# A change to a kernel

A Trainium2 kernel in raw Bass. Each change is traced through the code before it is run; then its result is given, and at the end why.

## The inputs

From the reference program:

~~~python
kernel_name = 'mk_macaron_d1_jaxref_r8_70c780'
~~~

The reference program's inputs, by name, type and shape:

~~~text
L0_attn_x: float32 [4, 1024, 128]
L0_attn_Wq: float32 [128, 128]
L0_attn_bq: float32 [128]
L0_attn_Wk: float32 [128, 128]
L0_attn_bk: float32 [128]
L0_attn_Wv: float32 [128, 128]
L0_attn_bv: float32 [128]
L0_attn_Wp: float32 [128, 128]
L0_attn_bp: float32 [128]
L0_ffn_wqkv: float32 [2, 128, 1536]
L0_ffn_q_scale: float32 [2, 64]
L0_ffn_k_scale: float32 [2, 64]
L0_ffn_wo: float32 [2, 512, 128]
L0_ffn_ln_g: float32 [2, 128]
L0_ffn_ln_b: float32 [2, 128]
L0_ffn_w1: float32 [2, 128, 682]
L0_ffn_b1: float32 [2, 682]
L0_ffn_w2: float32 [2, 341, 128]
L0_ffn_b2: float32 [2, 128]
~~~

## The kernel

This version passes the check below. Parts that the changes do not touch are left out, as marked.

~~~python
from contextlib import ExitStack
import numpy as np
import concourse.bass as bass
from concourse import mybir
FP32 = mybir.dt.float32
BF16 = mybir.dt.bfloat16
ALU = mybir.AluOpType
ACT = mybir.ActivationFunctionType
AX = mybir.AxisListType
P = 128
B, T, C = 4, 1024, 128
NT = T // P
LAYERS = 2
FH, FD, WIN = 8, 64, 64
PAIRS = FH // 2
INNER = FH * FD
# ... lines 17 to 34 left out
def rotary_tables():
    half = np.arange(0, FD, 2, dtype=np.float32)
# ... lines 37 to 83 left out
class LayerNorm:
# ... lines 85 to 125 left out
    def vector(self, dve):
        nc, m, N = self.nc, self.m, B * T // 512
        for n in range(N):
            dve.wait_ge(self.rstd_ready, n + 1)
            nc.vector.tensor_tensor(self.dst(n), m.bank[n % 4][:, :], self.rstd[:, n % 2, :], ALU.mult).then_inc(self.normed, 1)
# ... lines 131 to 144 left out
def setup_phase(nc, m, a, dst, binary, small_in, aw_in):
    ctx = ExitStack()
    with ctx:
        def sb(name, shape, dt=FP32):
            return ctx.enter_context(nc.sbuf_tensor(name, shape, dt))
        def sem(name):
            return semaphore(nc, m, ctx, name)
# ... lines 152 to 158 left out
        zeroed = sem("su_zeroed")
        x_in = sem("su_x_in")
        c_in = sem("su_c_in")
        w_in = sem("su_w_in")
        qkv_in = sem("su_qkv_in")
        t_in = sem("su_t_in")
        binary_out = sem("su_binary_out")
        summed, signs, scaled, turned, weights = (sem(f"su_{s}") for s in ("summed", "signs", "scaled", "turned", "weights"))
# ... lines 167 to 169 left out
        ready = sem("su_ready")
        x_tr = sem("su_x_tr")
        x_ev = sem("su_x_ev")
        bias_mm = sem("su_bias_mm")
        bias_done = sem("su_bias_done")
        tables = sem("su_tables")
# ... lines 176 to 181 left out
        def _(sp):
# ... lines 183 to 186 left out
            sp.wait_ge(zeroed, 1)
# ... lines 188 to 203 left out
        def _(pool):
# ... lines 205 to 208 left out
            nc.gpsimd.memset(m.mean_ones[:, :], 1.0 / C).then_inc(zeroed, 1)
            for i, name in enumerate(("Wq", "Wk", "Wv", "Wp")):
                pool.dma_start(w[:, i, :], a["L0_attn_" + name]).then_inc(aw_in, 16)
            pool.wait_ge(zeroed, 1)
# ... lines 213 to 220 left out
        def _(act):
            for q, name in enumerate(("L0_ffn_q_scale", "L0_ffn_k_scale")):
                rows = a[name].rearrange("(a l) d -> a l d", a=1)
                act.dma_start(scales[:, 0, :, q, :], rows.broadcast_to([P, LAYERS, FD])).then_inc(t_in, 16)
                for h in range(2):
                    o = 32 * h
                    act.dma_start(scales[:, 1, :, q, 32 - o:64 - o],
                                  rows[:, :, o:o + 32].broadcast_to([P, LAYERS, 32])).then_inc(t_in, 16)
            act.dma_start(base[:, :, :, :, :], a["rot"].rearrange("a p t q d -> p a t q d")).then_inc(t_in, 16)
# ... lines 230 to 233 left out
        def _(dve):
# ... lines 235 to 239 left out
            for n in range(B * NT // 4):
                dve.wait_ge(x_tr, n + 1)
                nc.vector.tensor_copy(m.X[:, n * 512:(n + 1) * 512], m.bank[n % 4][:, :]).then_inc(x_ev, 1)
# ... lines 243 to 256 left out
            for l in range(LAYERS):
                for k in range(2):
                    nc.vector.tensor_tensor(
                        m.tab[:, (l * 2 + k) * NT:(l * 2 + k + 1) * NT, :], base[:, k, :, :, :].rearrange("p t q d -> p t (q d)"),
                        scales[:, k, l, :, :].rearrange("p q d -> p (q d)").unsqueeze(1).broadcast_to([P, NT, 2 * FD]),
                        ALU.mult)
            dve.wait_ge(bias_mm, 1)
            dve.wait_ge(small_in, 16 * small_total)
            nc.vector.tensor_tensor(m.b1_all[:, :, :], m.bank[7][0:HC, 0:LAYERS * 2 * CH].rearrange("p (l k) -> p l k", l=LAYERS),
                                    b1_raw[:, :, :], ALU.add)
            for l in range(LAYERS):
                last = nc.vector.tensor_scalar(m.w_all[:, l, 512:512 + 2 * CH * HC], m.w_all[:, l, 512:512 + 2 * CH * HC],
                                               ln_g[:, l:l + 1], None, ALU.mult)
            last.then_inc(tables, 1)
        @block.tensor
        def _(pe):
            pe.wait_ge(ready, 1)
            for n in range(B * NT // 4):
# ... lines 275 to 278 left out
                for i in range(4):
                    last = nc.tensor.transpose(m.bank[n % 4][:, i * P:(i + 1) * P], x_rows[:, 4 * n + i, :], m.ident[:, :])
                last.then_inc(x_tr, 1)
            pe.wait_ge(x_ev, B * NT // 4)
            pe.wait_ge(zeroed, 1)
            norm.tensor(pe)
            pe.wait_ge(scaled, 1)
            for i in range(4):
                last = nc.tensor.transpose(m.bank[6][:, i * P:(i + 1) * P], w[:, i, :], m.ident[:, :])
# ... lines 288 to 296 left out
def ffn_phase(nc, m, name):
    ctx = ExitStack()
    with ctx:
        def sb(n, shape, dt=FP32):
            return ctx.enter_context(nc.sbuf_tensor(f"{name}_{n}", shape, dt))
        def sem(n):
            return semaphore(nc, m, ctx, f"{name}_{n}")
        hT = sb("hT", [P, B, P])
        rot = [sb(f"rot{b}", [P, 2 * INNER]) for b in range(B)]
        rot2 = [sb(f"rot2{i}", [P, 2 * INNER]) for i in range(2)]
        sq = [sb(f"sq{i}", [P, 2 * INNER]) for i in range(2)]
        ss = sb("ss", [P, B, 2 * FH])
        ssc = sb("ssc", [P, B, 2 * FH])
        log_ss = sb("log_ss", [P, B, 2 * FH])
        rnorm = sb("rnorm", [P, B, 2 * FH])
# ... lines 312 to 321 stand in the diff
        hn = sb("hn", [P, B * P])
        u = sb("u", [HC, CH, B * P])
        zeroed, x1_zero, x1_before, sums_seen = (sem(s) for s in ("zeroed", "x1_zero", "x1_before", "sums_seen"))
        ht_staged = [sem(f"ht_staged{i}") for i in range(2)]
        kprev_done, vprev_done, vmix_done = ([sem(f"{s}{b}") for b in range(B)]
# ... lines 327 to 338 stand in the diff
         lv_ready, rstd_ready, hn_ready, w2_ready, out_done) = [sem(s) for s in per_it]
        a_ready, g_ready, gelu_done, u_ready = sem("a_ready"), sem("g_ready"), sem("gelu_done"), sem("u_ready")
        block = ctx.enter_context(nc.Block())
        qk_pair = m.psum[:, 0:2, :]
        def pair(b):
            return m.psum[:, 2 + 2 * (b % 2):4 + 2 * (b % 2), :]
        V_BANK = A_BANK = m.bank[6]
# ... lines 346 to 348 left out
        class Tile:
            def __init__(self, l, t, it):
                self.l, self.t, self.it = l, t, it
                self.later = (t + NT - 1) // NT
            def cur(self, b):
                return self.it * B + (B + b + 1)
            def prev(self, b):
                return self.it * B + (b + 1)
            def now(self):
                return self.it + 2
            def before(self):
                return self.it + 1
            def chunk(self, k):
                return self.it * CH + (k + 1)
            def copied(self, copies=1):
                return self.it * (16 * copies) + 16 * copies
        def tile(it):
            return Tile(it // NT, it % NT, it)
        def turns(engine, turn, before_layer=None):
            turn(None, None, tile(0))
            turn(tile(0), None, tile(1))
            for l in range(LAYERS):
                last = l == LAYERS - 1
                if before_layer is not None:
                    before_layer(l)
                with engine.Fori(0, NT - 2 if last else NT) as t:
                    def ahead(k):
                        it = t + (l * NT + k)
                        return Tile(l, t + k, it) if last else Tile(it // NT, it % NT, it)
                    turn(ahead(1), Tile(l, t, t + l * NT), ahead(2))
            turn(tile(LAYERS * NT - 1), tile(LAYERS * NT - 2), None)
# ... lines 380 to 386 stand in the diff
            def project_qk(n, b):
                pe.wait_ge(ht_staged[b // 2], n.copied(2))
                pe.wait_ge(rot_done, n.cur(b) - 1)
                pe.wait_ge(sq_ready, n.cur(b) - 1)
                for i in range(2):
                    last = nc.tensor.matmul(qk_pair[:, i, :], hT[:, b, :],
                                            m.wqkv[:, bass.ds(n.l, 1), i * INNER:(i + 1) * INNER].rearrange("p a n -> p (a n)"),
                                            start=True, stop=True)
                last.then_inc(qk_ready, 1)
            def project_v(n, b):
                pe.wait_ge(v_evicted, n.cur(b) - 1)
                nc.tensor.matmul(V_BANK[:, :], hT[:, b, :],
                                 m.wqkv[:, bass.ds(n.l, 1), 2 * INNER:3 * INNER].rearrange("p a n -> p (a n)"),
                                 start=True, stop=True).then_inc(v_ready, 1)
            def turn_qk(n, b):
                pe.wait_ge(k_ready, n.cur(b))
                pe.wait_ge(ot_evicted, n.cur(b) - 2)
                for i in range(8):
                    last = nc.tensor.transpose(pair(b)[:, i // 4, (i % 4) * P:(i % 4 + 1) * P],
                                               rot[b][:, i * P:(i + 1) * P], m.ident[:, :])
                last.then_inc(tr_ready, 1)
            def scores(n, b):
                pe.wait_ge(qk_evicted, n.cur(b))
                for h2 in range(2):
                    nc.tensor.matmul(pair(b)[:, h2, :].rearrange("p (j n) -> p j n", j=PAIRS), m.ident_b[:, :],
                                     m.mask[:, bass.ds(n.later, 1), :].broadcast_to([P, PAIRS, P]),
                                     start=True, stop=False, skip_group_check=True)
                for j in range(PAIRS):
                    for h2 in range(2):
                        for w in range(2):
                            half = slice(FD * h2, FD * h2 + FD)
                            last = nc.tensor.matmul(
                                pair(b)[WIN * w:WIN * (w + 1), h2, j * P:(j + 1) * P],
                                qkT[b][half, 0, j, WIN * (w + 1):WIN * (w + 2)],
                                qkT[b][half, 1, j, WIN * w:WIN * (w + 2)],
# ... lines 422 to 428 stand in the diff
                last.then_inc(pt_ready, 1)
            def outputs(n, b):
                pe.wait_ge(pt_evicted, n.cur(b))
                pe.wait_ge(v_evicted, n.cur(b))
# ... lines 433 to 449 stand in the diff
                for k in range(4):
                    last = nc.tensor.matmul(G_BANK[:, :], m.w_all[:, f.l, k * P:(k + 1) * P],
                                            oT[:, k, :, :].rearrange("p b t -> p (b t)"), start=k == 0, stop=k == 3)
                last.then_inc(wo_ready, 1)
            def centre(f):
                pe.wait_ge(h2_staged, f.now())
                nc.tensor.matmul(G_BANK[:, :], m.centre[:, :], h2[:, :, :].rearrange("p b t -> p (b t)"),
                                 start=True, stop=True).then_inc(cen_ready, 1)
            def variance(f, n):
                if n:
                    pe.wait_ge(v_evicted, n.cur(B - 1))
                pe.wait_ge(csq_ready, f.now())
                nc.tensor.matmul(A_BANK[:, :], m.mean_ones[:, :], hn[:, :], start=True, stop=True).then_inc(var_ready, 1)
            def gated(f, k, alone=False):
                a_bank, g_bank = ag_banks(k, alone)
                if k == 0:
                    pe.wait_ge(hn_ready, f.now())
                elif not alone:
                    pe.wait_ge(u_ready, f.chunk(k - 1))
                nc.tensor.matmul(a_bank[0:HC, :], m.w_all[:, f.l, 512 + k * HC:512 + (k + 1) * HC],
                                 hn[:, :], start=True, stop=True).then_inc(a_ready, 1)
                nc.tensor.matmul(g_bank[0:HC, :], m.w_all[:, f.l, 512 + (CH + k) * HC:512 + (CH + k + 1) * HC],
                                 hn[:, :], start=True, stop=True).then_inc(g_ready, 1)
# ... lines 473 to 476 left out
                    last = nc.tensor.matmul(G_BANK[:, :], m.w_all[0:HC, f.l, 512 + 2 * CH * HC + k * P:512 + 2 * CH * HC + (k + 1) * P],
                                            u[:, k, :], start=k == 0, stop=k == CH - 1)
                last.then_inc(w2_ready, 1)
            def turn(n, f, x):
# ... lines 481 to 512 stand in the diff
                    gated(f, 0, n is None)
                if x:
# ... lines 515 to 530 stand in the diff
                if f:
# ... lines 532 to 547 stand in the diff
            for s in (sq_ready, v_evicted, rn_log, rn_ready, qk_evicted, p_ready, pt_evicted, ot_evicted):
                act.sem_inc(s, B)
            for s in (csq_ready, lv_ready, rstd_ready, h2_staged):
                act.sem_inc(s, 1)
            for b in range(B):
                act.sem_inc(vmix_done[b], 16)
            def squares(n, b):
                act.wait_ge(qk_ready, n.cur(b))
                act.wait_ge(ss_ready, n.cur(b) - 2)
                nc.scalar.activation(sq[b % 2][:, :], qk_pair, ACT.Square).then_inc(sq_ready, 1)
            def values(n, b):
                if isinstance(n.it, int):
                    act.wait_ge(zeroed, 2)
                act.wait_ge(v_ready, n.cur(b))
# ... lines 562 to 568 stand in the diff
                nc.scalar.activation(log_ss[:, b, :], ssc[:, b, :], ACT.Ln).then_inc(rn_log, 1)
                act.wait_ge(rn_log, n.cur(b))
                act.wait_ge(k_ready, n.prev(b))
                nc.scalar.activation(rnorm[:, b, :], log_ss[:, b, :], ACT.Exp, scale=-0.5).then_inc(rn_ready, 1)
            def evict_qk(n, b):
                if isinstance(n.it, int):
                    act.wait_ge(zeroed, 1)
                act.wait_ge(tr_ready, n.cur(b))
                act.wait_ge(s_ready, n.prev(b))
                act.wait_ge(kprev_done[b], n.copied())
                nc.scalar.activation(qkT[b][:, :, :, WIN:3 * WIN], pair(b).rearrange("p q (j i) -> p q j i", j=PAIRS),
                                     ACT.Copy).then_inc(qk_evicted, 1)
            def exponentials(n, b):
                act.wait_ge(shift_ready, n.cur(b))
                nc.scalar.activation(rot[b][:, :], rot[b][:, :], ACT.Exp).then_inc(p_ready, 1)
            def evict_probs(n, b):
                act.wait_ge(pt_ready, n.cur(b))
                act.wait_ge(pv_ready, n.cur(b) - 2)
# ... lines 587 to 593 stand in the diff
            def shift_tokens(f):
                act.wait_ge(x1_done, f.now())
                act.wait_ge(cen_ready, f.before())
                nc.scalar.activation(h2[0:64, :, :], x1[0:64, :, 1:P + 1], ACT.Copy)
                nc.scalar.activation(h2[64:128, :, :], x1[64:128, :, 0:P], ACT.Copy).then_inc(h2_staged, 1)
            def square_centred(f):
                act.wait_ge(cen_ready, f.now())
                nc.scalar.activation(hn[:, :], G_BANK[:, :], ACT.Square).then_inc(csq_ready, 1)
            def deviation(f):
                act.wait_ge(var_ready, f.now())
                nc.scalar.activation(hn[:, :], A_BANK[:, :], ACT.Ln, bias=m.eps[:, :]).then_inc(lv_ready, 1)
                act.wait_ge(lv_ready, f.now())
                nc.scalar.activation(hn[:, :], hn[:, :], ACT.Exp, scale=-0.5).then_inc(rstd_ready, 1)
            def gelu(f, k, alone=False):
                act.wait_ge(g_ready, f.chunk(k))
                nc.scalar.activation(u[:, k, :], ag_banks(k, alone)[1][0:HC, :], ACT.Gelu,
                                     bias=m.b1_all[:, f.l, CH + k:CH + k + 1]).then_inc(gelu_done, 1)
# ... lines 611 to 661 stand in the diff
                    values(x, 1)
                if n:
                    evict_probs(n, 3)
# ... lines 665 to 678 stand in the diff
            nc.vector.memset(x1[:, :, :], 0.0).then_inc(x1_zero, 1)
            dve.sem_inc(out_done, NT)
            def before_layer(l):
                dve.wait_ge(out_done, l * NT + NT)
# ... lines 683 to 685 left out
            def rotate(n, b):
                qk = qk_pair.rearrange("p q (h d) -> p q h d", h=FH)
                dve.wait_ge(sq_ready, n.cur(b))
                dve.wait_ge(pt_ready, n.prev(b))
                one = m.tab[:, bass.ds(n.l * (2 * NT) + n.t, 1), :].rearrange("p a (q d) -> p (a q) d", q=2).unsqueeze(2).broadcast_to([P, 2, FH, FD])
                nc.vector.tensor_tensor(rot[b][:, :].rearrange("p (q h d) -> p q h d", q=2, h=FH), qk, one, ALU.mult)
                dve.wait_ge(add_done, n.cur(b) - 2)
                two = m.tab[:, bass.ds(n.l * (2 * NT) + n.t + NT, 1), :].rearrange("p a (q d) -> p (a q) d", q=2).unsqueeze(2).broadcast_to([P, 2, FH, FD])
                dst = rot2[b % 2][:, :].rearrange("p (q h d) -> p q h d", q=2, h=FH)
                for i in range(2):
                    last = nc.vector.tensor_tensor(dst[:, :, :, 32 * i:32 * i + 32], qk[:, :, :, 32 - 32 * i:64 - 32 * i],
                                                   two[:, :, :, 32 * i:32 * i + 32], ALU.mult)
                last.then_inc(rot_done, 1)
            def sums(n, b):
                dve.wait_ge(ssc_ready, n.prev(b))
                nc.vector.tensor_reduce(ss[:, b, :], sq[b % 2][:, :].rearrange("p (h d) -> p h d", d=FD),
                                        AX.X, ALU.add).then_inc(ss_ready, 1)
            def maximum(n, b):
                dve.wait_ge(s_ready, n.cur(b))
                nc.vector.tensor_reduce(neg_max[:, b, :].rearrange("p (j a) -> p a j", a=2),
                                        pair(b).rearrange("p a (j n) -> p a j n", j=PAIRS),
                                        AX.X, ALU.max, negate=True).then_inc(max_ready, 1)
                dve.wait_ge(max_ready, n.cur(b))
                nc.vector.tensor_tensor(rot[b][:, :].rearrange("p (j a n) -> p a j n", j=PAIRS, a=2),
# ... lines 710 to 724 stand in the diff
                dve.wait_ge(out_done, f.it + NT)
                dve.wait_ge(h2_staged, f.before())
                nc.vector.tensor_copy(x1[:, :, 0:1], x1[:, :, P:P + 1]).then_inc(x1_before, 1)
                dve.wait_ge(x1_before, f.it + 1)
                dve.wait_ge(wo_ready, f.now())
                nc.vector.tensor_tensor(x1[:, :, 1:P + 1], G_BANK[:, :].rearrange("p (b t) -> p b t", b=B),
                                        x_in, ALU.add).then_inc(x1_done, 1)
            def scale_centred(f):
                dve.wait_ge(rstd_ready, f.now())
                nc.vector.tensor_tensor(hn[:, :], G_BANK[:, :], hn[:, :], ALU.mult).then_inc(hn_ready, 1)
            def gate(f, k, alone=False):
                dve.wait_ge(a_ready, f.chunk(k))
                dve.wait_ge(gelu_done, f.chunk(k))
                nc.vector.scalar_tensor_tensor(u[:, k, :], ag_banks(k, alone)[0][0:HC, :], m.b1_all[:, f.l, k:k + 1], u[:, k, :],
                                               ALU.add, ALU.mult).then_inc(u_ready, 1)
            def add_gated(f):
# ... lines 741 to 743 left out
                nc.vector.scalar_tensor_tensor(x_out, G_BANK[:, :].rearrange("p (b t) -> p b t", b=B), m.b2_all[:, f.l:f.l + 1],
                                               x1[:, :, 1:P + 1], ALU.add, ALU.add).then_inc(out_done, 1)
                if f.l == LAYERS - 1:
                    x = m.X[:, :].rearrange("p (b t) -> p b t", b=B)[:, :, bass.ds(f.t * P, P)]
                    dve.wait_ge(x1_zero, 1)
                    dve.wait_ge(out_done, f.it + NT + 1)
# ... lines 750 to 770 stand in the diff
                    rotate(x, 1)
                if f:
                    gate(f, 1, n is None)
# ... lines 774 to 802 stand in the diff
                pool.wait_ge(rot_done, n.cur(b))
                nc.gpsimd.tensor_tensor(rot[b][:, :], rot[b][:, :], rot2[b % 2][:, :], ALU.add).then_inc(add_done, 1)
            def clip(n, b):
                pool.wait_ge(ss_ready, n.cur(b))
                pool.wait_ge(rn_log, n.prev(b))
                pool.sem_inc(sums_seen, 1)
                nc.gpsimd.tensor_scalar(ssc[:, b, :], ss[:, b, :], 1e-24, None, ALU.max).then_inc(ssc_ready, 1)
            def normalise(n, b):
                pool.wait_ge(rn_ready, n.cur(b))
                pool.wait_ge(add_done, n.cur(b))
# ... lines 813 to 832 stand in the diff
                    clip(x, 2)
            turns(pool, turn)
        @block.sync
        def _(sp):
            def stage(n, pair_of_rows):
                if not isinstance(n.it, int):
                    if pair_of_rows == 0:
                        sp.lower_val(n.it + 1)
                    sp.wait_ge(zeroed, 2)
                two = slice(2 * pair_of_rows, 2 * pair_of_rows + 2)
                sp.wait_ge(v_ready, n.prev(2 * pair_of_rows + 1))
                sp.wait_ge(out_done, n.it + 1)
                for half in range(2):
                    rows = slice(64 * half, 64 * half + 64)
                    sp.dma_start(hT[rows, two, :], m.xs[rows, bass.ds(n.l, 1), two, bass.ds(n.t * P + (1 - half), P)]
                                 .rearrange("p a b t -> p (a b) t")).then_inc(ht_staged[pair_of_rows], 16)
            def keep_keys(n, b):
                if isinstance(n.it, int):
                    sp.wait_ge(zeroed, 2)
                sp.wait_ge(s_ready, n.prev(b))
                sp.dma_start(qkT[b][:, 1, :, 0:WIN], qkT[b][:, 1, :, 2 * WIN:3 * WIN]).then_inc(kprev_done[b], 16)
            def keep_values(n, b):
                sp.wait_ge(pv_ready, n.prev(b))
                sp.dma_start(v_mix[b][0:64, :, :], v_cur[b][64:128, :, :]).then_inc(vprev_done[b], 16)
            def mix(n, b):
                sp.wait_ge(v_evicted, n.cur(b))
                sp.dma_start(v_mix[b][64:128, :, :], v_cur[b][0:64, :, :]).then_inc(vmix_done[b], 16)
# ... lines 860 to 880 left out
def load_stacks(sp, scratch, Q, K, b, j, done):
    def quad(which):
        if isinstance(b, int):
# ... lines 884 to 887 left out
    sp.dma_start(Q[0:KROWS, :, :].rearrange("p h t -> p (h t)"),
                 quad(0).unsqueeze(0).broadcast_to([PARTS, PARTS * DH, 4 * T])).then_inc(done, 16)
    for i in range(PARTS):
        rows = slice(i * PARTS * DH, (i + 1) * PARTS * DH)
        sp.dma_start(K[rows, :, :].rearrange("p h t -> p (h t)"),
                     quad(1)[i * DH:(i + 1) * DH].unsqueeze(0).broadcast_to([PARTS, DH, 4 * T])).then_inc(done, 16)
def load_max_stacks(sp, scratch, Qm, Km, b, j, done):
    def head(which, h):
        v = scratch[which, b:b + 1] if isinstance(b, int) else scratch[which, bass.ds(b, 1)]
        at = slice(4 * j + h, 4 * j + h + 1) if isinstance(b, int) else bass.ds(j * 4 + h, 1)
        return v[:, 0:2, :, at, :].rearrange("a i d h t -> (a i d) (h t)")
    for h in range(4):
        group = slice(32 * h, 32 * h + 32)
        sp.dma_start(Qm[group, :], head(0, h).unsqueeze(0).broadcast_to([2, 2 * DH, T])).then_inc(done, 16)
        for i in range(2):
            half = slice(32 * h + 16 * i, 32 * h + 16 * i + 16)
            sp.dma_start(Km[half, :], head(1, h)[i * DH:(i + 1) * DH].unsqueeze(0).broadcast_to([2, DH, T])).then_inc(done, 16)
def project_phase(nc, m, a, stream, V, Y, Q, K, Qm, Km, scratch, binary):
    N = B * T // 512
    ctx = ExitStack()
    with ctx:
        def sb(n, shape, dt=FP32):
            return ctx.enter_context(nc.sbuf_tensor(f"prj_{n}", shape, dt))
        def sem(n):
            return semaphore(nc, m, ctx, f"prj_{n}")
# ... lines 913 to 920 left out
        loaded = sem("loaded")
        centred, squared, varred, logged, rstd_ready, normed = (
            sem(s) for s in ("centred", "squared", "varred", "logged", "rstd_ready", "normed"))
        qk_ready, part1, rest_ready, part2, part3, v_ready, v_done = (
            sem(s) for s in ("qk_ready", "part1", "rest_ready", "part2", "part3", "v_ready", "v_done"))
        stored = [[sem(f"stored{b}{i}") for i in range(2)] for b in range(B)]
        third_stored = [[sem(f"third_stored{b}{i}") for i in range(2)] for b in range(B)]
        stacks, zeroed = sem("stacks"), sem("zeroed")
# ... lines 929 to 934 left out
        def _(pe):
            for n in range(N + 2):
# ... lines 937 to 950 left out
                if n >= 2:
                    k = n - 2
                    pe.wait_ge(normed, k + 1)
                    for u in (2 * k, 2 * k + 1):
                        if u >= 3:
                            pe.wait_ge(rest_ready, u - 2)
                        nc.tensor.matmul(qk_bank[u % 3][:, :], m.att_w[:, u % 2, :], stream(k),
                                         start=True, stop=True).then_inc(qk_ready, 1)
# ... lines 959 to 963 left out
                    last.then_inc(v_ready, 1)
        @block.scalar
        def _(act):
            nc.scalar.preload_act_table_set("natural_log_exp_and_others")
            for n in range(N + 2):
# ... lines 969 to 985 left out
                if n >= 2:
                    for u in (2 * n - 4, 2 * n - 3):
                        act.wait_ge(qk_ready, u + 1)
# ... lines 989 to 994 left out
        def _(dve):
            nc.vector.memset(K[1][64:ROWS, :, :].rearrange("p h t -> p (h t)").bitcast(FP32), ONES_BF16)
            for n in range(1, N + 2):
                if n <= N:
                    k = n - 1
                    dve.wait_ge(rstd_ready, k + 1)
                    nc.vector.tensor_tensor(stream(k), cen_bank[k % 2][:, :], rstd[:, k % 2, :], ALU.mult).then_inc(normed, 1)
                if n == 2:
                    dve.wait_ge(loaded, 16 * 5)
                if n >= 2:
                    k = n - 2
                    for u in (2 * k, 2 * k + 1):
# ... lines 1007 to 1009 left out
                        nc.vector.scalar_tensor_tensor(rest[:, u % 2, :], qk_bank[u % 3][:, :], m.att_bias[:, u % 2:u % 2 + 1],
                                                       part(u, 0), ALU.add, ALU.subtract).then_inc(rest_ready, 1)
                        dve.wait_ge(rest_ready, u + 1)
                        nc.vector.tensor_copy(part(u, 1), rest[:, u % 2, :]).then_inc(part2, 1)
                    dve.wait_ge(v_ready, k + 1)
                    nc.vector.tensor_tensor(V[:, 4 * k:4 * k + 4, :], v_bank[:, :].rearrange("p (i o) -> p i o", i=4),
                                            m.bv_row[:, :].unsqueeze(1).broadcast_to([P, 4, C]), ALU.add).then_inc(v_done, 1)
        @block.gpsimd
        def _(pool):
            for tile, value in ((Q[0], 0.0), (K[0], ONES_BF16), (Q[1], 0.0), (Q[2], 0.0), (K[2], ONES_BF16)):
                nc.gpsimd.memset(tile[64:ROWS, :, :].rearrange("p h t -> p (h t)").bitcast(FP32), value).then_inc(zeroed, 1)
            pool.wait_ge(zeroed, 5)
# ... lines 1022 to 1028 left out
        def _(sp):
# ... lines 1030 to 1032 left out
            sp.dma_start(m.bv_row[:, :], a["L0_attn_bv"].rearrange("(a n) -> a n", a=1).broadcast_to([P, C])).then_inc(loaded, 16)
# ... lines 1034 to 1048 left out
def attention_phase(nc, m, a, V, Y, Q, K, Qm, Km, scratch):
    ctx = ExitStack()
    with ctx:
        def sb(n, shape, dt=FP32):
            return ctx.enter_context(nc.sbuf_tensor(f"att_{n}", shape, dt))
        def sem(n):
            return semaphore(nc, m, ctx, f"att_{n}")
# ... lines 1056 to 1062 left out
        rden = sb("rden", [P, 2, 4, 4])
        (set_up, ring_filled, ring_freed, combined, slot_free, rows_in, e_filled, e_done, av_done,
         o_evicted, rd_ready, v_staged) = (sem(s) for s in (
             "set_up", "ring_filled", "ring_freed", "combined", "slot_free", "rows_in", "e_filled",
             "e_done", "av_done", "o_evicted", "rd_ready", "v_staged"))
        stack_in, max_in = ([sem(f"{name}{s}") for s in range(SLOTS)] for name in ("stack_in", "max_in"))
# ... lines 1069 to 1091 left out
        class Quad:
# ... lines 1093 to 1112 left out
            def half(self, qc, ahead=0):
# ... lines 1114 to 1123 left out
        def _(pe):
            def fill(use, q, bank, freed):
# ... lines 1126 to 1139 left out
                else:
                    _, ahead, qc = use
                    pe.wait_ge(o_evicted, q.half(qc, ahead) + 1)
# ... lines 1143 to 1149 left out
            def scores(q, u, e):
                qc, kt = u // NT, u % NT
                pe.wait_ge(e_done, q.pairs(u, e))
                for h in (2 * e, 2 * e + 1):
                    last = nc.tensor.matmul(e_slot(e)[:, h % 2, :], K[q.slot()][:, h, kt * P:(kt + 1) * P],
                                            Q[q.slot()][:, h, qc * 512:(qc + 1) * 512], start=True, stop=True)
                last.then_inc(e_filled, 1)
            def products(q, u, ahead=0):
                qc, kt = u // NT, u % NT
                if kt == 0:
                    pe.wait_ge(o_evicted, q.half(qc, ahead))
# ... lines 1161 to 1187 left out
        def _(act):
            def evict(q, qc, ahead=0):
                act.wait_ge(av_done, q.step(NT * qc + NT - 1 + ahead * STEPS) + 2)
                act.wait_ge(rd_ready, q.half(qc, ahead))
# ... lines 1192 to 1208 left out
            act.sem_inc(rd_ready, 2)
# ... lines 1210 to 1212 left out
        def _(dve):
            def drain(use, q, bank, filled):
# ... lines 1215 to 1222 left out
                else:
                    _, ahead, qc = use
                    out = bank[:, :].rearrange("p (i g r) -> p i g r", i=4, g=4)
                    nc.vector.reciprocal(rden[:, qc, :, :], out[:, :, :, DH]).then_inc(rd_ready, 1)
                    dve.wait_ge(rd_ready, q.half(qc, ahead) + 2)
# ... lines 1228 to 1294 left out
def output_phase(nc, m, Y):
    N = B * T // 512
    ctx = ExitStack()
    with ctx:
        def sem(n):
            return semaphore(nc, m, ctx, f"outp_{n}")
        yT = ctx.enter_context(nc.sbuf_tensor("outp_yT", [P, 2, 512], FP32))
        turned, evicted, projected, added = (sem(s) for s in ("turned", "evicted", "projected", "added"))
# ... lines 1303 to 1327 left out
        def _(dve):
            for n in range(N):
                x = m.X[:, n * 512:(n + 1) * 512]
                dve.wait_ge(projected, n + 1)
                nc.vector.scalar_tensor_tensor(x, m.bank[2 + n % 2][:, :], m.att_bias[:, 2:3], x,
                                               ALU.add, ALU.add).then_inc(added, 1)
# ... lines 1334 to 1365 left out
        def sb(name, shape, dt=FP32):
            return ctx.enter_context(nc.sbuf_tensor(name, shape, dt))
# ... lines 1368 to 1370 left out
        m.X = sb("X", [P, B * T])
# ... lines 1372 to 1377 left out
        m.ident = sb("ident", [P, P])
        m.centre = sb("centre", [P, P])
# ... lines 1380 to 1429 left out
~~~

## The check

Each version is built for the chip and then run in the instruction-level simulator with its race detector on. The run must end, and the outputs must be finite and agree with the reference within bounds. A version can fail by a data race, a semaphore race, a deadlock, NaN or inf, wrong values, a read of memory that it has not written, or a refusal by the build. The simulator fills memory that was never written with NaN and refuses most reads of bytes that still belong to an earlier tile. The race detector takes semaphore waits and drains, with what follows from them, as order. Queue order serves between TensorE's matmuls and transposes, except in the row-tile case below; on another engine it does not order a compute instruction's write after an earlier compute instruction's read, whatever the distance. It also counts as data races, when nothing orders them, two engines on one PSUM bank and 32-partition quadrant, reads included; two matmuls from different row tiles of one tiling mode into one bank and quadrant; and two Pool instructions in which different Q7 cores both read or both write the same 16 partitions, the cores being counted from each operand's start partition. A wait on an engine's compute instruction covers its earlier compute instructions. Most reads of SBUF or PSUM bytes last written under another tensor's name are refused, padding included.

## Change 1, to the kernel above

~~~diff
--- before.py
+++ after.py
@@ -312,10 +312,10 @@
         qkT = [sb(f"qkT{b}", [P, 2, PAIRS, 3 * WIN]) for b in range(B)]
         neg_max = sb("neg_max", [P, B, FH])
         probsT = [sb(f"probsT{i}", [P, FH, P]) for i in range(2)]
-        v_cur = [sb(f"v_cur{b}", [P, FH, FD + 1]) for b in range(B)]
-        v_mix = [sb(f"v_mix{b}", [P, FH, FD + 1]) for b in range(B)]
+        v_cur = [sb(f"v_cur{b}", [P, FH, FD]) for b in range(B)]
+        v_mix = [sb(f"v_mix{b}", [P, FH, FD]) for b in range(B)]
         rden = sb("rden", [P, B, FH])
-        o = [sb(f"o{i}", [P, INNER]) for i in range(2)]
+        den = sb("den", [P, B, FH])
         oT = sb("oT", [P, 4, B, P])
         x1 = sb("x1", [P, B, P + 1])
         h2 = sb("h2", [P, B, P])
@@ -327,12 +327,12 @@
                                              for s in ("kprev_done", "vprev_done", "vmix_done"))
         per_b = ("qk_ready", "v_ready", "sq_ready", "ss_ready", "ssc_ready", "rn_log", "rn_ready",
                  "rot_done", "add_done", "k_ready", "tr_ready", "qk_evicted", "v_evicted", "s_ready",
-                 "max_ready", "shift_ready", "p_ready", "pt_ready", "pt_evicted", "pv_ready", "rd_ready",
-                 "o_ready", "ot_ready", "ot_evicted")
+                 "max_ready", "shift_ready", "p_ready", "den_ready", "rd_ready", "pn_ready", "pt_ready",
+                 "pt_evicted", "pv_ready", "ot_evicted")
         (qk_ready, v_ready, sq_ready, ss_ready, ssc_ready, rn_log, rn_ready,
          rot_done, add_done, k_ready, tr_ready, qk_evicted, v_evicted, s_ready,
-         max_ready, shift_ready, p_ready, pt_ready, pt_evicted, pv_ready, rd_ready,
-         o_ready, ot_ready, ot_evicted) = [sem(s) for s in per_b]
+         max_ready, shift_ready, p_ready, den_ready, rd_ready, pn_ready, pt_ready,
+         pt_evicted, pv_ready, ot_evicted) = [sem(s) for s in per_b]
         per_it = ("wo_ready", "x1_done", "h2_staged", "cen_ready", "csq_ready", "var_ready",
                   "lv_ready", "rstd_ready", "hn_ready", "w2_ready", "out_done")
         (wo_ready, x1_done, h2_staged, cen_ready, csq_ready, var_ready,
@@ -380,7 +380,7 @@
             turn(None, tile(LAYERS * NT - 1), None)
         @block.tensor
         def _(pe):
-            for s in (qk_ready, v_ready, tr_ready, s_ready, pt_ready, pv_ready, ot_ready):
+            for s in (qk_ready, v_ready, tr_ready, s_ready, pt_ready, pv_ready):
                 pe.sem_inc(s, B)
             for s in (wo_ready, cen_ready, var_ready, w2_ready):
                 pe.sem_inc(s, 1)
@@ -422,7 +422,7 @@
                                 start=False, stop=True, skip_group_check=True)
                 last.then_inc(s_ready, 1)
             def turn_probs(n, b):
-                pe.wait_ge(p_ready, n.cur(b))
+                pe.wait_ge(pn_ready, n.cur(b))
                 for h in range(FH):
                     last = nc.tensor.transpose(pair(b)[:, h // 4, (h % 4) * P:(h % 4 + 1) * P],
                                                rot[b][:, h * P:(h + 1) * P], m.ident[:, :])
@@ -433,17 +433,14 @@
                 pe.wait_ge(vmix_done[b], n.copied() + 16)
                 pe.wait_ge(vprev_done[b], n.copied())
                 for h in range(FH):
+                    half = slice(FD * (h % 2), FD * (h % 2) + FD)
                     for w in range(2):
+                        o = (h // 2) * P + WIN * w
                         last = nc.tensor.matmul(
-                            pair(b)[WIN * w:WIN * (w + 1), h // 4, (h % 4) * (FD + 1):(h % 4 + 1) * (FD + 1)],
-                            probsT[b % 2][:, h, WIN * w:WIN * (w + 1)], (v_cur if w else v_mix)[b][:, h, :],
+                            pair(b)[half, 0, o:o + WIN],
+                            (v_cur if w else v_mix)[b][:, h, :], probsT[b % 2][:, h, WIN * w:WIN * (w + 1)],
                             start=True, stop=True)
                 last.then_inc(pv_ready, 1)
-            def turn_outputs(n, b):
-                pe.wait_ge(o_ready, n.cur(b))
-                for i in range(4):
-                    last = nc.tensor.transpose(pair(b)[:, 0, i * P:(i + 1) * P], o[b % 2][:, i * P:(i + 1) * P], m.ident[:, :])
-                last.then_inc(ot_ready, 1)
             def project_out(f):
                 pe.wait_ge(ot_evicted, f.cur(B - 1))
                 pe.wait_ge(out_done, f.it + NT)
@@ -481,32 +478,31 @@
                 if n:
                     project_qk(n, 3)
                     turn_qk(n, 1)
+                if f:
+                    project_out(f)
+                if n:
+                    scores(n, 1)
                     turn_probs(n, 0)
-                if f:
-                    project_out(f)
-                if n:
-                    scores(n, 1)
+                    project_v(n, 3)
+                if f:
+                    centre(f)
+                if n:
                     outputs(n, 0)
-                    project_v(n, 3)
-                    turn_outputs(n, 0)
-                if f:
-                    centre(f)
                 if x:
                     project_qk(x, 0)
                 if n:
                     turn_qk(n, 2)
+                if f:
+                    variance(f, n)
+                if n:
+                    scores(n, 2)
                     turn_probs(n, 1)
-                if f:
-                    variance(f, n)
-                if n:
-                    scores(n, 2)
-                    outputs(n, 1)
                 if x:
                     if f:
                         pe.wait_ge(lv_ready, f.now())
                     project_v(x, 0)
                 if n:
-                    turn_outputs(n, 1)
+                    outputs(n, 1)
                 if f:
                     if x:
                         pe.wait_ge(v_evicted, x.cur(0))
@@ -515,16 +511,15 @@
                     project_qk(x, 1)
                 if n:
                     turn_qk(n, 3)
+                if f:
+                    gated(f, 1, n is None)
+                if n:
+                    scores(n, 3)
                     turn_probs(n, 2)
                 if f:
-                    gated(f, 1, n is None)
-                if n:
-                    scores(n, 3)
+                    gated(f, 2, n is None)
+                if n:
                     outputs(n, 2)
-                if f:
-                    gated(f, 2, n is None)
-                if n:
-                    turn_outputs(n, 2)
                 if x:
                     project_qk(x, 2)
                     turn_qk(x, 0)
@@ -532,16 +527,13 @@
                     project_down(f, n is None)
                 if x:
                     project_v(x, 1)
+                    scores(x, 0)
                 if n:
                     turn_probs(n, 3)
                 if x:
-                    scores(x, 0)
+                    project_v(x, 2)
                 if n:
                     outputs(n, 3)
-                if x:
-                    project_v(x, 2)
-                if n:
-                    turn_outputs(n, 3)
             turns(pe, turn)
         @block.scalar
         def _(act):
@@ -562,7 +554,7 @@
                 act.wait_ge(pv_ready, n.prev(b))
                 act.wait_ge(vprev_done[b], n.copied())
                 act.wait_ge(vmix_done[b], n.copied())
-                nc.scalar.activation(v_cur[b][:, :, 0:FD], V_BANK[:, :].rearrange("p (h d) -> p h d", h=FH),
+                nc.scalar.activation(v_cur[b][:, :, :].rearrange("p h d -> p (h d)"), V_BANK[:, :],
                                      ACT.Copy).then_inc(v_evicted, 1)
             def norms(n, b):
                 act.wait_ge(ssc_ready, n.cur(b))
@@ -587,7 +579,7 @@
                 nc.scalar.activation(probsT[b % 2][:, :, :].rearrange("p h t -> p (h t)"),
                                      pair(b).rearrange("p a n -> p (a n)"), ACT.Copy).then_inc(pt_evicted, 1)
             def evict_outputs(n, b):
-                act.wait_ge(ot_ready, n.cur(b))
+                act.wait_ge(pv_ready, n.cur(b))
                 act.wait_ge(wo_ready, n.before())
                 nc.scalar.activation(oT[:, :, b, :], pair(b)[:, 0, :].rearrange("p (k t) -> p k t", k=4),
                                      ACT.Copy).then_inc(ot_evicted, 1)
@@ -611,51 +603,56 @@
             def turn(n, f, x):
                 if not n:
                     nc.scalar.preload_act_table_set("natural_log_exp_and_others")
+                if f:
+                    evict_outputs(f, 3)
                 if n:
                     squares(n, 3)
                     evict_qk(n, 1)
+                if f:
+                    shift_tokens(f)
+                if n:
                     evict_probs(n, 0)
-                if f:
-                    shift_tokens(f)
-                if n:
                     norms(n, 3)
                     values(n, 3)
+                if f:
+                    square_centred(f)
+                if n:
+                    exponentials(n, 1)
                     evict_outputs(n, 0)
-                if f:
-                    square_centred(f)
-                if n:
-                    exponentials(n, 1)
                 if x:
                     squares(x, 0)
                 if n:
                     evict_qk(n, 2)
+                if f:
+                    deviation(f)
+                if n:
                     evict_probs(n, 1)
-                if f:
-                    deviation(f)
                 if x:
                     values(x, 0)
                     norms(x, 0)
                 if n:
+                    exponentials(n, 2)
                     evict_outputs(n, 1)
-                    exponentials(n, 2)
                 if f:
                     gelu(f, 0, n is None)
                 if x:
                     squares(x, 1)
                 if n:
                     evict_qk(n, 3)
+                if f:
+                    gelu(f, 1, n is None)
+                if n:
                     evict_probs(n, 2)
                 if f:
-                    gelu(f, 1, n is None)
                     gelu(f, 2, n is None)
-                if n:
-                    evict_outputs(n, 2)
                 if f and n:
                     nc.scalar.preload_act_table_set("natural_log_exp_and_others")
                 if n:
                     exponentials(n, 3)
                 if x:
                     norms(x, 1)
+                if n:
+                    evict_outputs(n, 2)
                 if x:
                     squares(x, 2)
                     evict_qk(x, 0)
@@ -665,14 +662,11 @@
                 if x:
                     norms(x, 2)
                     values(x, 2)
-                if n:
-                    evict_outputs(n, 3)
-                if x:
                     exponentials(x, 0)
             turns(act, turn)
         @block.vector
         def _(dve):
-            for s in (ss_ready, rot_done, max_ready, shift_ready, rd_ready, o_ready):
+            for s in (ss_ready, rot_done, max_ready, shift_ready, den_ready, rd_ready):
                 dve.sem_inc(s, B)
             for s in (x1_done, hn_ready):
                 dve.sem_inc(s, 1)
@@ -710,15 +704,13 @@
                                         pair(b).rearrange("p a (j n) -> p a j n", j=PAIRS),
                                         neg_max[:, b, :].rearrange("p (j a) -> p a j", a=2).unsqueeze(3).broadcast_to([P, 2, PAIRS, P]),
                                         ALU.add).then_inc(shift_ready, 1)
-            def divide(n, b):
-                dve.wait_ge(pv_ready, n.cur(b))
-                out = pair(b)[:, :, 0:4 * (FD + 1)].rearrange("p a (h d) -> p a h d", h=4)
-                nc.vector.reciprocal(rden[:, b, :].rearrange("p (a h) -> p a h", a=2), out[:, :, :, FD]).then_inc(rd_ready, 1)
-                dve.wait_ge(rd_ready, n.cur(b))
-                dve.wait_ge(ot_ready, n.cur(b) - 2)
-                nc.vector.tensor_tensor(o[b % 2][:, :].rearrange("p (a h d) -> p a h d", a=2, h=4), out[:, :, :, 0:FD],
-                                        rden[:, b, :].rearrange("p (a h) -> p a h", a=2).unsqueeze(3).broadcast_to([P, 2, 4, FD]),
-                                        ALU.mult).then_inc(o_ready, 1)
+            def denominators(n, b):
+                dve.wait_ge(p_ready, n.cur(b))
+                nc.vector.tensor_reduce(den[:, b, :], rot[b][:, :].rearrange("p (h n) -> p h n", h=FH),
+                                        AX.X, ALU.add).then_inc(den_ready, 1)
+                dve.wait_ge(den_ready, n.cur(b))
+                dve.wait_ge(pn_ready, n.prev(b))
+                nc.vector.reciprocal(rden[:, b, :], den[:, b, :]).then_inc(rd_ready, 1)
             def add_attention(f):
                 x_in = m.xs[:, f.l, :, bass.ds(f.t * P + 1, P)]
                 dve.wait_ge(x1_zero, 1)
@@ -750,21 +742,24 @@
                     nc.vector.scalar_tensor_tensor(x, x_out, 0.5, x, ALU.mult, ALU.add)
             def turn(n, f, x):
                 if n:
+                    denominators(n, 0)
                     rotate(n, 3)
                     sums(n, 3)
                 if f:
                     add_attention(f)
                 if n:
-                    divide(n, 0)
                     maximum(n, 1)
+                if n:
+                    denominators(n, 1)
                 if x:
                     rotate(x, 0)
                     sums(x, 0)
                 if f:
                     scale_centred(f)
                 if n:
-                    divide(n, 1)
                     maximum(n, 2)
+                if n:
+                    denominators(n, 2)
                 if f:
                     gate(f, 0, n is None)
                 if x:
@@ -774,29 +769,28 @@
                 if x:
                     sums(x, 1)
                 if n:
-                    divide(n, 2)
                     maximum(n, 3)
                 if f:
                     gate(f, 2, n is None)
+                if n:
+                    denominators(n, 3)
                 if x:
                     rotate(x, 2)
                     sums(x, 2)
                 if f:
                     add_gated(f)
-                if n:
-                    divide(n, 3)
                 if x:
                     maximum(x, 0)
             turns(dve, turn, before_layer)
         @block.gpsimd
         def _(pool):
-            for s in (add_done, ssc_ready, k_ready):
+            for s in (add_done, ssc_ready, k_ready, pn_ready):
                 pool.sem_inc(s, B)
             for b in range(B):
                 last = nc.gpsimd.memset(qkT[b][:, 1, :, 2 * WIN:3 * WIN], 0.0)
             last.then_inc(zeroed, 1)
             for b in range(B):
-                last = nc.gpsimd.memset(v_cur[b][:, :, :], 1.0)
+                last = nc.gpsimd.memset(v_cur[b][:, :, :], 0.0)
             last.then_inc(zeroed, 1)
             pool.wait_ge(zeroed, 2)
             def add(n, b):
@@ -813,20 +807,31 @@
                 qk = rot[b][:, :].rearrange("p (h d) -> p h d", d=FD)
                 nc.gpsimd.tensor_tensor(qk, qk, rnorm[:, b, :].unsqueeze(2).broadcast_to([P, 2 * FH, FD]),
                                         ALU.mult).then_inc(k_ready, 1)
+            def normalise_probs(n, b):
+                pool.wait_ge(rd_ready, n.cur(b))
+                p = rot[b][:, :].rearrange("p (h n) -> p h n", h=FH)
+                nc.gpsimd.tensor_tensor(p, p, rden[:, b, :].unsqueeze(2).broadcast_to([P, FH, P]),
+                                        ALU.mult).then_inc(pn_ready, 1)
             def turn(n, f, x):
                 if n:
+                    normalise_probs(n, 0)
                     normalise(n, 2)
                     add(n, 3)
                     clip(n, 3)
                 if n:
+                    normalise_probs(n, 1)
                     normalise(n, 3)
                 if x:
                     add(x, 0)
                     clip(x, 0)
+                if n:
+                    normalise_probs(n, 2)
                 if x:
                     normalise(x, 0)
                     add(x, 1)
                     clip(x, 1)
+                if n:
+                    normalise_probs(n, 3)
                 if x:
                     normalise(x, 1)
                     add(x, 2)
~~~

### Trace

1. Hunks in order.
- Buffers: `v_cur`, `v_mix` shrink to `[P, FH, FD]`; `o` goes, `den` comes.
- Semaphores: `o_ready`, `ot_ready` go; `den_ready`, `pn_ready` come; their starting increments follow.
- PE: `turn_probs` waits `pn_ready`; `outputs` swaps operands and writes `pair(b)[half, 0, o:o+WIN]`; `turn_outputs` goes; the turn is reordered.
- ACT: `values` writes all of `v_cur`; `evict_outputs` waits `pv_ready`; the turn is reordered and `evict_outputs(·,3)` moves to the next turn as `f`.
- DVE: `divide` becomes `denominators`, moved before the transposes.
- Pool: `normalise_probs` is new; the `v_cur` memset value becomes 0.0.

2. Space and names. `o` took 2 × 2048 bytes per partition, `den` takes 4 × 8 × 4 = 128, and the v tiles shrink. There are still 24 per-b semaphores, so no limit is approached.

3. Are the new product's shapes and placement right? `(v_cur if w else v_mix)[b][:, h, :]` is [128 keys, 64] and stationary; `probsT[..., WIN*w:WIN*(w+1)]` is [128, 64] and moving. The output is 64 × 64 with d on partitions.
- h=0, w=0: partitions 0..63, columns 0..63.
- h=3, w=1: partitions 64..127, o = 1·128+64 = 192.
- h=7, w=1: partitions 64..127, columns 448..511, the end of one 2 KiB bank.
`evict_outputs` splits the bank as `(k t)`, so `oT[p, k, b, t]` holds inner index k·128+p = 64h+d with h = 2k + p//64. That is the row order `project_out` expects from `w_all[..., k*P:(k+1)*P]`, as the removed transpose of `o` gave it.

4. Could the 16 products disturb each other? Every one has `start=True, stop=True` and nothing accumulates. The Trainium skill's PSUM page says a first matmul clears bits and not data, so neighbours keep their results. K is 128 in each, so only column tiles 0 and 64 differ, not row tiles. All 128 partitions × 512 columns are written before the eviction.

5. Does the denominator still equal the old one? The old ones column summed each query's probabilities over 128 keys. `rot[b]` is `(h n)` with h = 2j+a by the `(j a n)` write in `maximum`, and the reduce runs over n for each h. `normalise_probs` multiplies the same view by `rden[:, b, h]`. Dividing before the linear product gives the same value. The mask is added before the shift, so the denominator has the same masked terms. The initial `v_cur` of 0 replaces 1 in rows weighted by masked probabilities; the mask's fill is left out, but a zero padding value is at least finite.

6. `rot[b]` ordering. Exponentials end with `p_ready`; `denominators` waits it, reads, increments `den_ready`, and reciprocal increments `rd_ready`. Pool waits `rd_ready` before writing in place, so the reduce is covered. PE waits `pn_ready`. The next `rotate` waits `pt_ready` at `n.prev(b)`. The chain closes for RAW and WAR both.

7. Is the next write of `den[:, b]` ordered after the earlier reciprocal's read on DVE? Queue order does not give this. `pn_ready` at `n.prev(b)` is awaited only after the reduce. However `rotate(n, b)` earlier in DVE order waited `pt_ready` for prev(b), which follows `pn_ready`, which follows `rd_ready` of that reciprocal. So it is ordered. `rden` is rewritten after the explicit `pn_ready` wait, with Pool's read finished.

8. Semaphore values. At it=0, b=0: `pn_ready` prev = 1, met by the Pool's starting 4; cur = 5 needs the first `normalise_probs`. `rd_ready` and `den_ready` start at 4 from DVE and are stepped in b order 0,1,2,3. Each has one incrementing engine. No printed wait on `ot_ready` or `o_ready` remains.

9. PSUM `pair(b)`. `turn_probs` overwrites scores after `pn_ready`, hence after `maximum` read them through shift and `p_ready`. `outputs` waits `pt_evicted`; `evict_outputs` waits `pv_ready`; `turn_qk` waits `ot_evicted` at cur(b)−2, which for `turn_qk(n,1)` is (f,3). ACT opens the turn with that eviction. DVE no longer reads outputs, so no two engines meet there.

10. Deadlock, middle turn. On entry exponentials(n,0) and outputs(f,3) are done or need only earlier work.
- ACT evicts (f,3); PE does project_qk(n,3), turn_qk(n,1), project_out(f); ACT squares(n,3), evict_qk(n,1); PE scores(n,1).
- DVE denominators(n,0), rotate(n,3), add_attention, maximum(n,1). Pool normalise_probs(n,0) releases turn_probs(n,0), then evict_probs(n,0) after shift_tokens.
- Pool clip(n,3) lets norms(n,3) run; project_v(n,3) lets values(n,3) run; centre, square_centred; exponentials(n,1) then releases denominators(n,1). outputs(n,0) is evicted.
- project_qk(x,0) leads to squares(x,0) and rotate(x,0); turn_qk(n,2) has ot_evicted(n,0). variance needs values(n,3), already passed; deviation precedes scale_centred.
- scores(n,2), maximum(n,2); turn_probs(n,1), evict_probs(n,1); project_v(x,0), values(x,0), norms(x,0), exponentials(n,2). The last releases denominators(n,2), which stands before gate(f,0).

11. Second half. outputs(n,1), evicted before gelu(f,0). PE's `v_evicted` x.cur(0) is met; gated 0, gelu 0, gate 0. turn_qk(n,3), evict_qk(n,3), gated 1, gelu 1, scores(n,3). normalise_probs(n,2) lets turn_probs(n,2) run, then evict_probs(n,2). gate 1 follows rotate(x,1); gated 2, gelu 2; maximum(n,3) needs scores(n,3) only; exponentials(n,3); norms(x,1) has clip(x,1). outputs(n,2) is evicted before evict_qk(x,0), as turn_qk(x,0) needs ot_evicted(n,2). project_down, project_v(x,1), scores(x,0), then turn_probs(n,3) with `pn_ready` from normalise_probs(n,3). evict_probs(n,3), values(x,2), outputs(n,3), exponentials(x,0) after add_gated and maximum(x,0). No cycle.

12. Ends. The first turn has x only; turn_qk(x,0) needs `ot_evicted` 3, and 4 are preset. The last has f only: ACT evicts (f,3), project_out waits it, so any bank used under `alone` comes after that read. `oT` reuse is held by `wo_ready` at before().

13. SP copies. Values and mix now move 64 columns on both sides, and v_mix rows 0..63 and 64..127 are both written before `outputs`. The SP turn is left out; `pv_ready` still comes in b order, and the waits in outputs(n,1), now after project_v(x,0), name no x copy.

14. New operands: Pool touches only SBUF (`rot`, `rden`) from partition 0; reciprocal and reduce are fp32 in SBUF; each is written before it is read.

15. No fault is met. The riskiest new access is the Pool write in place to `rot[b]`, closed by `pool.wait_ge(rd_ready, n.cur(b))` and PE's `pn_ready` wait. The remaining doubt is the hidden SP order. The forecast is a pass.

Verdict before the run: it passes the check (chance of passing: 87 in 100).

### Result

The version passed the check. It also gave the right result on a Trainium2 chip.

## Why change 1 passed

A near version read memory that it had not written, or went out of bounds:

~~~text
RuntimeError: Attempt to read data for sbuf tensor f0_v_cur0 (id: 53) accessed memory that's uninitialized
~~~

From that version to this one:

~~~diff
--- before.py
+++ after.py
@@ -549,4 +549,6 @@
                 nc.scalar.activation(sq[b % 2][:, :], qk_pair, ACT.Square).then_inc(sq_ready, 1)
             def values(n, b):
+                if isinstance(n.it, int):
+                    act.wait_ge(zeroed, 2)
                 act.wait_ge(v_ready, n.cur(b))
                 act.wait_ge(pv_ready, n.prev(b))
@@ -788,5 +790,8 @@
                 last = nc.gpsimd.memset(qkT[b][:, 1, :, 2 * WIN:3 * WIN], 0.0)
             last.then_inc(zeroed, 1)
-            pool.wait_ge(zeroed, 1)
+            for b in range(B):
+                last = nc.gpsimd.memset(v_cur[b][:, :, :], 0.0)
+            last.then_inc(zeroed, 1)
+            pool.wait_ge(zeroed, 2)
             def add(n, b):
                 pool.wait_ge(rot_done, n.cur(b))
@@ -839,5 +844,5 @@
                     if pair_of_rows == 0:
                         sp.lower_val(n.it + 1)
-                    sp.wait_ge(zeroed, 1)
+                    sp.wait_ge(zeroed, 2)
                 two = slice(2 * pair_of_rows, 2 * pair_of_rows + 2)
                 sp.wait_ge(v_ready, n.prev(2 * pair_of_rows + 1))
@@ -849,5 +854,5 @@
             def keep_keys(n, b):
                 if isinstance(n.it, int):
-                    sp.wait_ge(zeroed, 1)
+                    sp.wait_ge(zeroed, 2)
                 sp.wait_ge(s_ready, n.prev(b))
                 sp.dma_start(qkT[b][:, 1, :, 0:WIN], qkT[b][:, 1, :, 2 * WIN:3 * WIN]).then_inc(kprev_done[b], 16)
~~~

The weak place is the first read of `v_cur`. On the first tile, `keep_values` copies `v_cur[b][64:128, :, :]` into `v_mix[b][0:64, :, :]`. Its only wait is `pv_ready` at `n.prev(b)`, which `pe.sem_inc(s, B)` already meets. No eviction has filled `v_cur` by then, and `values` itself waits for `vprev_done`, so this copy comes first. The memset must supply those bytes.

The ones column no longer needs a memset of 1.0, but this version keeps one with 0.0: `nc.gpsimd.memset(v_cur[b][:, :, :], 0.0)`. `values` waits `zeroed` 2 before it overwrites the tile, and `keep_keys` holds the SP queue at the same count on integer tiles; that it precedes `keep_values` there is likely, since the SP turn is left out.

The near version has no such memset and its counts stop at 1. Its message, uninitialised data of `f0_v_cur0`, fits that first copy; the reader is not named, so this is likely. The rule comes from the check: a version can fail by a read of memory that it has not written.

The rest holds: each product fills its own 64 by 64 block, and `rot` passes from ACT to DVE, Pool and PE through `p_ready`, `rd_ready` and `pn_ready`.

The trace in hindsight. The forecast was right. Steps 3 to 9 carry the decision: block placement, the denominator, the `rot` chain and the presets (1 and 5 for `pn_ready`, and in step 12 3 against 4 for `ot_evicted`) recount correctly.

The trace came near the real risk in step 5, which notes the initial `v_cur` of 0, but never named `keep_values` as its first reader. Step 14 covers only the new operands, so the place where the near version broke was left unargued.

Step 13 leaned on the left-out SP order and step 12 on the left-out `ag_banks`. The pass settles both for the simulator, and the chip's right result supports them there.

To carry over. When a change removes the reason for an initial fill, such as a ones column, find the first reader of every byte the fill covered, including copies whose waits are met by starting increments, before judging the fill needless.
